# A change to a kernel

A Trainium2 kernel in raw Bass. Each change is traced through the code before it is run; then its result is given, and at the end why.

## The inputs

From the reference program:

~~~python
kernel_name = 'mk_decoder_preln_d1_seqx_r4_d495e4'
~~~

The reference program's inputs, by name, type and shape:

~~~text
x: float32 [2, 1024, 256]
ctx_1024: float32 [2, 154, 256]
fside_Bx16xSxS2_0: float32 [2, 16, 1024, 154]
mask_Bx16xSxS2_bk1: bool [2, 16, 1024, 154]
L0_attn_w_qkv: float32 [256, 768]
L0_attn_w_out: float32 [512, 256]
L0_attn_alpha: float32 [16]
L0_attn_beta: float32 [16]
L0_xattn_Wq: float32 [256, 1024]
L0_xattn_bq: float32 [1024]
L0_xattn_Wk: float32 [256, 1024]
L0_xattn_bk: float32 [1024]
L0_xattn_Wv: float32 [256, 1024]
L0_xattn_bv: float32 [1024]
L0_xattn_Wo: float32 [1024, 256]
L0_xattn_bo: float32 [256]
L0_ffn_gate_w: float32 [8, 256]
L0_ffn_gate_b: float32 [8]
L0_ffn_w1: float32 [8, 256, 352]
L0_ffn_b1: float32 [8, 352]
L0_ffn_w3: float32 [8, 256, 352]
L0_ffn_b3: float32 [8, 352]
L0_ffn_w2: float32 [8, 352, 256]
L0_ffn_b2: float32 [8, 256]
L0_ffn_sw1: float32 [256, 352]
L0_ffn_sb1: float32 [352]
L0_ffn_sw3: float32 [256, 352]
L0_ffn_sb3: float32 [352]
L0_ffn_sw2: float32 [352, 256]
L0_ffn_sb2: float32 [256]
~~~

## The kernel

This version passes the check below. Parts that the changes do not touch are left out, as marked.

~~~python
from contextlib import ExitStack
import numpy as np
import concourse.bass as bass
from concourse import mybir
ALU = mybir.AluOpType
ACT = mybir.ActivationFunctionType
AX = mybir.AxisListType
F32 = mybir.dt.float32
U8 = mybir.dt.uint8
I32 = mybir.dt.int32
U32 = mybir.dt.uint32
P = 128
B = 2
S = 1024
D = 256
N = B * S
NT = N // P
NCH = 4
CT = 512
H = 16
SK = 154
HK = 160
PW = 2 * SK
NE = 8
F = 352
MT = [(0, 128), (128, 128), (256, 96)]
BIG = 3.0e38
RG = 17 * P
NS = (2 * N + NE * (P - 1)) // P
XW = D + 1
XROWS = NE * RG + 7 * P
ZROWS = 2 * N + NE * P + 7 * P
class Engine:
    def __init__(self, sem):
        self.sem, self.count, self.items = sem, 0, []
    def do(self, fn, *waits, sig=True):
        self.items.append((waits, fn, sig))
        self.count += sig
        return (self.sem, self.count)
    def dma(self, sem, total, out, in_, *waits):
        self.items.append((waits, lambda e: e.dma_start(out, in_).then_inc(sem, 16), False))
        return (sem, total)
    def wait(self, *waits):
        self.items.append((waits, None, False))
    def play(self, eng):
        seen = {}
        for waits, fn, sig in self.items:
            for sem, value in waits:
                if seen.get(id(sem), 0) < value:
                    eng.wait_ge(sem, value)
                    seen[id(sem)] = value
            if fn is not None:
                ins = fn(eng)
                if sig:
                    ins.then_inc(self.sem, 1)
def decoder(nc, A, xs, zs, out):
    with ExitStack() as ctx:
        def sb(name, shape, dt=F32):
            return ctx.enter_context(nc.sbuf_tensor(name, shape, dt))
        sems = [0]
        def sem():
            sems[0] += 1
            return ctx.enter_context(nc.semaphore(f"s{sems[0]}"))
        pe, dve, act, pool, sp = (Engine(sem()) for _ in range(5))
        banks = [ctx.enter_context(nc.psum_tensor(f"bank{i}", [P, 512], F32)) for i in range(8)]
        freed = [()] * 8
        turn = [0]
        def bank():
            i = turn[0] % 8
            turn[0] += 1
            return i, banks[i], freed[i]
        x = sb("x", [P, NT, D])
        ident = sb("ident", [P, P])
        ones = sb("ones", [P, P])
        cst = sb("cst", [P, 2])
        xn = sb("xn", [P, 4, XW])
        xnT = sb("xnT", [P, 3, 2, CT])
        st = sb("st", [P, 4, 6])
        mv = sb("mv", [P, 4, 2])
        sd = sb("sd", [P, 4])
        rs = sb("rs", [P, 4])
        dec = sb("dec", [P, 2, 2])
        dec2 = sb("dec2", [P, 2, 2])
        carry = sb("carry", [P, 2, 8])
        wq = sb("wq", [P, 2, 1024])
        wo = sb("wo", [P, 8, D])
        bqk = sb("bqk", [P, 2, 8])
        bq8 = sb("bq8", [P, 8])
        boB = sb("boB", [P, D])
        mx = sb("mx", [P, 4, 4, H])
        gw = sb("gw", [P, 2, NE])
        gbB = sb("gbB", [P, NE])
        iot = sb("iot", [P, NE])
        eoff = sb("eoff", [P, NE])
        slot = sb("slot", [P, NS])
        tokid = sb("tokid", [P, NT, 2], I32)
        b13 = sb("b13", [P, 2, 3])
        sw1 = sb("sw1", [P, 2, F])
        sw3 = sb("sw3", [P, 2, F])
        sw2 = sb("sw2", [P, 3, D])
        hA = sb("hA", [P, 256])
        hZ = sb("hZ", [P, 3, 256])
        lg = sb("lg", [P, 4, NE])
        ga = sb("ga", [P, 4, NE])
        gm = sb("gm", [P, 4])
        o1 = sb("o1", [P, NT, NE])
        o2 = sb("o2", [P, NT, NE])
        gt = sb("gt", [P, 4, NE])
        cnt = sb("cnt", [P, 5, NE])
        posf = sb("posf", [P, 2, 4])
        pos = sb("pos", [P, NCH, 2, 4], I32)
        wsel = sb("wsel", [P, 2, NT])
        nti = sb("nti", [P, NE], I32)
        ntf = sb("ntf", [P, NE])
        end = sb("end", [P, NE])
        se = sb("se", [P, 3, NS])
        sei = sb("sei", [P, 2, NS], I32)
        prow = sb("prow", [P, NE], I32)
        KV = sb("KV", [P, 2 * 8 * PW + 2 * 3 * 8 * P])
        kbd = KV[:, 0:4928].rearrange("p (b j n) -> p b j n", b=B, j=8)
        vbd = KV[:, 4928:11072].rearrange("p (b t j n) -> p b t j n", b=B, t=3, j=8)
        eb = KV[:, 0:NE * 960]
        R3 = sb("R3", [P, 6656])
        wqkv = R3[:, 0:1536].rearrange("p (k n) -> p k n", k=2)
        wout = R3[:, 1536:2560].rearrange("p (k n) -> p k n", k=4)
        wk = R3[:, 2560:4608].rearrange("p (k n) -> p k n", k=2)
        wv = R3[:, 4608:6656].rearrange("p (k n) -> p k n", k=2)
        fs = R3[:, 0:2 * 2464].rearrange("p (s h k) -> p s h k", s=2, h=H)
        mk = R3[:, 4928:4928 + 2 * 616].bitcast(U8).rearrange("p (s h k) -> p s h k", s=2, h=H)
        sb2B = R3[:, 6160:6416]
        tri = R3[:, 6416:6544]
        ew2 = R3[:, 0:NE * 768]
        R2 = sb("R2", [P, 5120])
        ctxT = R2[:, 0:616].rearrange("p (k n) -> p k n", k=2)
        ctxV = R2[:, 616:2152].rearrange("p (k b t n) -> p k b t n", k=2, b=B, t=3)
        bvB = R2[:, 2152:3176]
        sel = R2[:, 3176:3304].rearrange("p (j n) -> p j n", j=4)
        selT = R2[0:32, 3304:3816].rearrange("p (j n) -> p j n", j=4)
        pT = R2[:, 0:3072].rearrange("p (s j t q) -> p s j t q", s=2, j=2, t=3)
        oT = R2[:, 3072:5120].rearrange("p (j q) -> p j q", j=8)
        xsl = R2[:, 0:4 * XW].rearrange("p (s n) -> p s n", s=4)
        xsT = R2[:, 1028:1540].rearrange("p (s k q) -> p s k q", s=2, k=2)
        sA = R2[:, 1540:2244].rearrange("p (s n) -> p s n", s=2)
        sZ = R2[:, 2244:2948].rearrange("p (s n) -> p s n", s=2)
        sT = R2[:, 2948:3716].rearrange("p (s m q) -> p s m q", s=2, m=3)
        cmp_ = R2[:, 4740:4740 + NS * NE].rearrange("p (s n) -> p s n", s=NS)
        sY = R2[:, 3716:4740].rearrange("p (s n) -> p s n", s=4)
        R1 = sb("R1", [P, 12800])
        qb = R1[:, 0:1024].rearrange("p (k n) -> p k n", k=2)
        kb = R1[:, 1024:2048].rearrange("p (k n) -> p k n", k=2)
        kvb = R1[:, 2048:3072].rearrange("p (k n) -> p k n", k=2)
        runs = [R1[:, a:a + 4096].rearrange("p (w j n) -> p w j n", w=2, j=4) for a in (3072, 8704)]
        tmp = R1[:, 7168:8192]
        den = R1[0:32, 8192:8704]
        qT = R1[:, 0:2048].rearrange("p (j n) -> p j n", j=8)
        att = R1[:, 2048:12288].rearrange("p (s h k) -> p s h k", s=4, h=H)
        ew13 = R1[:, 0:NE * 1408]
        zb = R1[:, 0:8192].rearrange("p (c w t n) -> p c w t n", c=NCH, w=2, t=4)
        def load(q, parts, *waits):
            s = sem()
            total = 16 * len(parts)
            for o, i in parts:
                q.dma(s, total, o, i, *waits)
            return (s, total)
        def rows(v, n):
            return v.rearrange("(a n) -> a n", a=1).broadcast_to([P, n])
        xv = A["x"].rearrange("b (t p) d -> p (b t) d", p=P)
        outv = out.rearrange("b (t p) d -> p (b t) d", p=P)
        t_x = [load(sp, [(x[:, 0:4, :], xv[:, 0:4, :])])]
        t_cst = load(act, [(ident[:, :], A["ident"]), (dec[:, :, :], A["decay"]), (cst[:, :], A["cst"]),
                           (sel, A["sel"]), (selT, A["selT"])])
        t_wqkv = load(sp, [(wqkv, A["L0_attn_w_qkv"].rearrange("(k p) n -> p k n", p=P))])
        for c in range(1, NCH):
            t_x.append(load(sp, [(x[:, 4 * c:4 * c + 4, :], xv[:, 4 * c:4 * c + 4, :])]))
        t_ctx = load(act, [(ctxT, A["ctxT"].rearrange("(k p) n -> p k n", p=P)),
                           (R2[:, 616:2152].rearrange("p (k n) -> p k n", k=2),
                            A["ctxV"].rearrange("(k p) n -> p k n", p=P)),
                           (bqk[:, :, :], A["bqk"]), (bvB, rows(A["L0_xattn_bv"], 1024))])
        t_wk = load(sp, [(wk, A["L0_xattn_Wk"].rearrange("(k p) n -> p k n", p=P))])
        t_wv = load(sp, [(wv, A["L0_xattn_Wv"].rearrange("(k p) n -> p k n", p=P))])
        t_wout = load(sp, [(wout, A["L0_attn_w_out"].rearrange("(k p) n -> p k n", p=P))])
        t_wq = load(sp, [(wq[:, :, :], A["L0_xattn_Wq"].rearrange("(k p) n -> p k n", p=P))])
        t_wo = load(sp, [(wo[:, :, :], A["L0_xattn_Wo"].rearrange("(k p) n -> p k n", p=P)),
                         (boB[:, :], rows(A["L0_xattn_bo"], D))])
        t_sm = load(sp, [(gw[:, :, :], A["gateT"]), (gbB[:, :], rows(A["L0_ffn_gate_b"], NE)),
                         (b13[:, :, :], A["b13"]),
                         (iot[:, :], A["iota"]), (eoff[:, :], A["eoff"]),
                         (slot[:, :], A["slot"]), (tokid[:, :, :], A["tokid"]),
                         (sw1[:, :, :], A["L0_ffn_sw1"].rearrange("(k p) n -> p k n", p=P)),
                         (sw3[:, :, :], A["L0_ffn_sw3"].rearrange("(k p) n -> p k n", p=P)),
                         (sw2[:, 0:2, :], A["L0_ffn_sw2"][0:256].rearrange("(k p) n -> p k n", p=P)),
                         (sw2[0:96, 2, :], A["L0_ffn_sw2"][256:352])])
        xs_sem = sem()
        xs_total = [0]
        xp_sem = sem()
        sp.dma(xp_sem, 16, xs[NE * RG:XROWS, :], A["pad"][NE * P:15 * P, :])
        t_kz = pool.do(lambda e: e.memset(kbd, 0.0))
        t_vz = pool.do(lambda e: e.memset(vbd, 0.0))
        t_on = pool.do(lambda e: e.memset(ones[:, :], 1.0))
        t_c0 = pool.do(lambda e: e.memset(cnt[:, 4, :], 0.0))
        xn_free = [()]
        ring = [0]
        xnT_free = [(), (), ()]
        def norm(c, ready):
            for i in range(4):
                t = 4 * c + i
                a = dve.do(lambda e, t=t, i=i: e.bn_stats(st[:, i, :], x[:, t, :]), *ready)
                a = dve.do(lambda e, i=i: e.bn_aggr(mv[:, i, :], st[:, i, :]), a)
            s = act.do(lambda e: e.activation(sd[:, :], mv[:, :, 1], ACT.Sqrt, bias=cst[:, 0:1]), a, t_cst)
            r = dve.do(lambda e: e.reciprocal(rs[:, :], sd[:, :]), s)
            for i in range(4):
                t = 4 * c + i
                a = dve.do(lambda e, t=t, i=i: e.tensor_scalar(xn[:, i, 0:D], x[:, t, :], mv[:, i, 0:1],
                                                                rs[:, i:i + 1], ALU.subtract, ALU.mult),
                           r, *xn_free[0])
            xn_free[0] = ()
            return a
        def turned(a):
            r = ring[0] % 3
            ring[0] += 1
            done = []
            for k in range(2):
                n, ps, fr = bank()
                for i in range(4):
                    w = pe.do(lambda e, ps=ps, i=i, k=k: e.transpose(
                        ps[:, i * P:(i + 1) * P], xn[:, i, k * P:(k + 1) * P], ident[:, :]),
                        a, t_cst, *fr, sig=(i == 3))
                g = act.do(lambda e, ps=ps, k=k, r=r: e.copy(xnT[:, r, k, :], ps[:, :]), w, *xnT_free[r])
                freed[n] = (g,)
                done.append(g)
            xn_free[0] += (w,)
            return r, tuple(done)
        t_d = act.do(lambda e: e.activation(dec2[:, :, :], dec[:, :, :], ACT.Exp, scale=-1.0), t_cst)
        t_d = dve.do(lambda e: e.tensor_scalar(dec2[:, :, :], dec2[:, :, :], 1.0, None, ALU.add), t_d)
# ... lines 235 to 242 left out
        def scan(c, rT):
            r, xT = rT
            run = runs[c % 2]
            def project(blk):
                n, ps, fr = bank()
                for k in range(2):
                    w = pe.do(lambda e, ps=ps, k=k, blk=blk: e.matmul(
                        ps[:, :], wqkv[:, k, blk * P:(blk + 1) * P], xnT[:, r, k, :],
                        start=(k == 0), stop=(k == 1)), *xT, t_wqkv, *fr, sig=(k == 1))
                return n, ps, w
            tk = {}
            for name, first, buf in (("k", 2, kb), ("q", 0, qb)):
                for blk in range(2):
                    n, ps, w = project(first + blk)
                    act.do(lambda e, ps=ps: e.activation(tmp[:, 0:512], ps[:, :], ACT.Exp), w, *tmp_free[0])
                    e2 = act.do(lambda e, ps=ps: e.activation(tmp[:, 512:1024], ps[:, :], ACT.Relu))
# ... lines 259 to 294 left out
        def mixed(c):
# ... lines 296 to 298 left out
            for j in range(4):
                w = pe.do(lambda e, ps=ps, j=j: e.matmul(ps[0:32, :], sel[:, j, :], run[:, 0, j, :],
                                                         start=(j == 0), stop=(j == 3)),
                          qk[0, j], t_cst, *fr, sig=(j == 3))
            d = dve.do(lambda e, ps=ps: e.tensor_scalar(den, ps[0:32, :], 1e-6, None, ALU.max), w, *den_free[0])
            freed[n] = (d,)
            d = dve.do(lambda e: e.reciprocal(den, den), d)
            on = []
            for j in range(4):
# ... lines 308 to 312 left out
                freed[n] = (g,)
                on.append(g)
            den_free[0] = (w,)
            for t in range(4):
                n, ps, fr = bank()
                for j in range(4):
                    w = pe.do(lambda e, ps=ps, j=j, t=t: e.matmul(
                        ps[:, 0:D], run[:, 1, j, t * P:(t + 1) * P], wout[:, j, :],
                        start=(j == 0), stop=(j == 3)), on[j], t_wout, *fr, sig=(j == 3))
                g = dve.do(lambda e, ps=ps, c=c, t=t: e.tensor_tensor(
                    x[:, 4 * c + t, :], ps[:, 0:D], x[:, 4 * c + t, :], ALU.add), w)
# ... lines 324 to 327 left out
        def context():
            t_b = dve.do(lambda e: e.tensor_scalar(bq8[:, :], bqk[:, 0, :], 0.125, None, ALU.mult), t_ctx)
            for j in range(8):
                n, ps, fr = bank()
                for k in range(2):
                    w = pe.do(lambda e, ps=ps, k=k, j=j: e.matmul(
                        ps[:, 0:2 * SK], wk[:, k, j * P:(j + 1) * P], ctxT[:, k, :], start=(k == 0), stop=(k == 1)),
                        t_ctx, t_wk, *fr, sig=(k == 1))
                for b in range(B):
                    for r in range(2):
# ... lines 338 to 342 left out
            for b in range(B):
                for t, segs in enumerate([[(0, 128, 0)], [(0, 32, 0), (32, 64, 1), (64, 128, 1)], [(0, 58, 1)]]):
                    for h in range(2):
                        n, ps, fr = bank()
                        for k in range(2):
                            w = pe.do(lambda e, ps=ps, k=k, b=b, t=t, h=h: e.matmul(
                                ps[:, :], ctxV[:, k, b, t, :], wv[:, k, h * 512:(h + 1) * 512],
                                start=(k == 0), stop=(k == 1)), t_ctx, t_wv, *fr, sig=(k == 1))
                        for lo, hi, r in segs:
                            t_v = dve.do(lambda e, ps=ps, b=b, t=t, h=h, lo=lo, hi=hi, r=r: e.tensor_tensor(
# ... lines 353 to 357 left out
            kv_done.extend([t_b, t_k, t_v, w])
        fs_sem = [sem() for _ in range(2)]
        fs_free = [(), ()]
        att_free = [()] * 4
# ... lines 362 to 364 left out
        def queries(u, rT):
# ... lines 366 to 370 left out
            for j in range(8):
                n, ps, fr = bank()
                for k in range(2):
                    w = pe.do(lambda e, ps=ps, k=k, j=j: e.matmul(
                        ps[:, 0:256], wq[:, k, j * P:(j + 1) * P], xnT[:, r, k, cols], start=(k == 0), stop=(k == 1)),
                        *xT, t_wq, *fr, sig=(k == 1))
                g = act.do(lambda e, ps=ps, j=j: e.activation(qT[:, j, :], ps[:, 0:256], ACT.Identity,
                                                              bias=bq8[:, j:j + 1], scale=0.125),
                           w, kv_done[0], *q_free[0])
                freed[n] = (g,)
            xnT_free[r] = (w,)
            return (g,)
        def fetch(t):
            s = t % 2
            sp.dma(fs_sem[s], 0, fs[:, s, :, :], A["fside"][t], *fs_free[s])
            sp.dma(fs_sem[s], 0, mk[:, s, :, :], A["mask"][t])
        def scores(u, tq):
            for t in (2 * u, 2 * u + 1):
# ... lines 389 to 418 left out
        def scaled(u):
            for t in (2 * u, 2 * u + 1):
                a4 = t % 4
                e1 = probs[t]
                g = dve.do(lambda e, a4=a4: e.reciprocal(mx[:, a4, 3, :], mx[:, a4, 2, :]), e1)
                probs[t] = pool.do(lambda e, a4=a4: e.tensor_tensor(
                    att[:, a4, :, 0:SK], att[:, a4, :, 0:SK],
                    mx[:, a4, 3, :].rearrange("p (h a) -> p h a", a=1).broadcast_to([P, H, SK]), ALU.mult), g, e1)
        pT_free = [(), ()]
        oT_free = [()]
        def values(u):
# ... lines 430 to 432 left out
            def product(jj, s, ev):
                n, ps, fr = bank()
                for i in range(2):
                    for tt, m in enumerate([128, 128, 58]):
                        w2 = pe.do(lambda e, ps=ps, i=i, tt=tt, m=m, jj=jj, s=s: e.matmul(
                            ps[:, i * 256:(i + 1) * 256], vbd[0:m, b, tt, 2 * jj + i, :], pT[0:m, s, i, tt, :],
                            start=(tt == 0), stop=(tt == 2)), *ev, kv_done[2], *fr, sig=(tt == 2))
                pT_free[s] = (w2,)
                g = dve.do(lambda e, ps=ps, jj=jj: e.tensor_copy(
                    oT[:, 2 * jj:2 * jj + 2, :], ps[:, :].rearrange("p (i q) -> p i q", i=2)), w2, *oT_free[0])
                freed[n] = (g,)
                oc.append(g)
            for jj in range(4):
                s = jj % 2
                ev = []
                n2, ps2, fr2 = bank()
                for i in range(2):
                    j = 2 * jj + i
                    n, ps, fr = bank()
                    for tt, (lo, m) in enumerate([(0, 128), (128, 128), (256, 58)]):
                        for q in range(2):
# ... lines 454 to 456 left out
                            w = pe.do(lambda e, o=o, a4=a4, j=j, lo=lo, m=m: e.transpose(
                                o, att[:, a4, 2 * j:2 * j + 2, :].rearrange("p r k -> p (r k)")[:, lo:lo + m],
                                ident[:, :]), probs[2 * u + q], *fr, *fr2, sig=(q == 1))
                        if tt == 1:
                            g = act.do(lambda e, ps=ps, s=s, i=i: e.copy(
                                pT[:, s, i, 0:2, :], ps[:, :].rearrange("p (t q) -> p t q", t=2)), w, *pT_free[s])
                            freed[n] = (g,)
                            ev.append(g)
                g = dve.do(lambda e, ps2=ps2, s=s: e.tensor_copy(
                    pT[0:58, s, :, 2, :], ps2[0:58, :].rearrange("p (i q) -> p i q", i=2)), w, *pT_free[s])
                freed[n2] = (g,)
                ev.append(g)
                if pend:
                    product(*pend)
# ... lines 471 to 474 left out
            for q in range(2):
                t = 2 * u + q
                n, ps, fr = bank()
                for j in range(8):
                    w = pe.do(lambda e, ps=ps, j=j, q=q: e.matmul(
                        ps[:, 0:D], oT[:, j, q * P:(q + 1) * P], wo[:, j, :], start=(j == 0), stop=(j == 7)),
                        oc[j // 2], t_wo, *fr, sig=(j == 7))
                g = dve.do(lambda e, ps=ps, t=t: e.tensor_tensor(x[:, t, :], ps[:, 0:D], x[:, t, :], ALU.add),
                           w, *normed[u])
# ... lines 484 to 486 left out
        def per_token(v):
            return v.rearrange("p (t a) -> p t a", a=1).broadcast_to([P, 4, NE])
        def per_expert(v):
            return v.rearrange("p (a n) -> p a n", a=1).broadcast_to([P, 4, NE])
        def dstep(fn, *waits):
            return dve.do(fn, (dve.sem, dve.count), *waits)
        x3 = {}
        added = {}
        gate_done = {}
        def third(c):
# ... lines 497 to 503 left out
            for i in range(4):
                for k in range(2):
                    w = pe.do(lambda e, ps=ps, k=k, i=i: e.matmul(
                        ps[:, NE * i:NE * i + NE], xnT[:, r, k, i * P:(i + 1) * P], gw[:, k, :],
                        start=(k == 0), stop=(k == 1)), *xT, t_sm, *fr, sig=(k == 1))
            p1, p2 = o1[:, 4 * c:4 * c + 4, :], o2[:, 4 * c:4 * c + 4, :]
            lg4 = ps[:, 0:4 * NE].rearrange("p (t n) -> p t n", t=4)
# ... lines 511 to 534 left out
        def placed(c):
# ... lines 536 to 538 left out
            pe.do(lambda e, ps=ps: e.matmul(ps[:, 0:32], tri, gt2, start=True, stop=True),
                  g, t_s2, *fr, sig=False)
            w = pe.do(lambda e, ps=ps: e.matmul(ps[:, 32:64], ones[:, :], gt2, start=True, stop=True), t_on)
            dstep(lambda e: e.tensor_copy(cnt[:, 0, :], cnt[:, 4, :]), t_c0)
# ... lines 543 to 553 left out
            for k in range(2):
# ... lines 555 to 558 left out
                for i in range(4):
                    pool.items.append(((g, ids), lambda e, i=i, k=k: e.indirect_dma_start(
                        out=xs, out_offset=bass.IndirectOffsetOnAxis(
                            ap=pos[:, c, k, i:i + 1].bitcast(U32), axis=0),
                        in_=xn[:, i, :], in_offset=None).then_inc(xs_sem, 16), False))
            xn_scattered[0] = ((xs_sem, xs_total[0]),)
            xn_free[0] += xn_scattered[0]
# ... lines 566 to 568 left out
        def shared_in(c, half):
# ... lines 570 to 572 left out
            for m, (lo, mw) in enumerate(MT):
                n, ps, fr = bank()
                for q, wm in enumerate((sw1, sw3)):
                    for k in range(2):
                        w = pe.do(lambda e, ps=ps, k=k, wm=wm, lo=lo, mw=mw, q=q: e.matmul(
                            ps[0:mw, q * 256:q * 256 + 256], wm[:, k, lo:lo + mw], xnT[:, r, k, cols],
                            start=(k == 0), stop=(k == 1)), *xT, t_sm, *fr, sig=(q == 1 and k == 1))
                a = act.do(lambda e, ps=ps, m=m, mw=mw: e.activation(
                    hA[0:mw, :], ps[0:mw, 0:256], ACT.Identity, bias=b13[0:mw, 0, m:m + 1]), w, *hA_free[0])
# ... lines 582 to 585 left out
                hA_free[0] = (g,)
                zt.append(act.do(lambda e, m=m, mw=mw: e.activation(
                    hZ[0:mw, m, :], hZ[0:mw, m, :], ACT.Silu), g))
            xnT_free[r] = (w,)
            part[c, half] = zt
        def shared_out(c, half):
            zt = part[c, half]
            for i in range(2):
                t = 4 * c + 2 * half + i
                n, ps, fr = bank()
                for m, (lo, mw) in enumerate(MT):
                    w = pe.do(lambda e, ps=ps, m=m, mw=mw, i=i: e.matmul(
                        ps[:, 0:D], hZ[0:mw, m, i * P:(i + 1) * P], sw2[0:mw, m, :],
                        start=(m == 0), stop=(m == 2)), zt[m], *fr, sig=(m == 2))
                g = dve.do(lambda e, ps=ps, t=t: e.tensor_tensor(x[:, t, :], ps[:, 0:D], x[:, t, :], ALU.add),
                           w, *added[c])
# ... lines 602 to 625 left out
        mixed(3)
        late = early + run_free[1] + den_free[0] + (kv_done[3], kv_done[2])
        t_az = pool.do(lambda e: e.memset(att[:, :, :, SK:HK], 0.0), *late)
        for i in range(4):
            att_free[i] = late + (t_az,)
        fs_free[:] = [late, late]
        pT_free[:] = [late, late]
        oT_free[0] = late
        t_s2 = load(sp, [(sb2B, rows(A["L0_ffn_sb2"], D)), (tri, A["tri"])], *late)
        fetch(0)
        fetch(1)
# ... lines 637 to 654 left out
            if u < 7:
                tq = queries(u + 1, rT)
            if u in fill:
                shared_out(*fill[u])
            if u in (2, 4, 6):
                third(u // 2 - 1)
        values(7)
        third(3)
        shared_in(2, 1)
        shared_out(2, 1)
        placed(3)
        late = att_free[3] + oT_free[0] + pT_free[0] + pT_free[1]
        ew_sem, ew2_sem = sem(), sem()
        for ex in range(NE):
            d = ew2_sem
            sp.dma(d, 0, ew2[:, ex * 768:ex * 768 + 512].rearrange("p (k n) -> p k n", k=2),
                   A["L0_ffn_w2"][ex, 0:256].rearrange("(k p) n -> p k n", p=P), *t_r3)
            sp.dma(d, 0, ew2[0:96, ex * 768 + 512:ex * 768 + 768], A["L0_ffn_w2"][ex, 256:352])
        t_ew2 = (ew2_sem, 256)
        sp.dma(ew_sem, 0, eb, A["ebias"].broadcast_to([P, NE * 960]), *late)
        for ex in range(NE):
            for q, wm in enumerate(("L0_ffn_w1", "L0_ffn_w3")):
                sp.dma(ew_sem, 0, ew13[:, ex * 1408 + q * 704:ex * 1408 + q * 704 + 704].rearrange(
                    "p (k n) -> p k n", k=2), A[wm][ex].rearrange("(k p) n -> p k n", p=P))
        t_ew = (ew_sem, 272)
        n_e = cnt[:, 4, :]
        dstep(lambda e: e.tensor_tensor(ntf[:, :], n_e, eoff[:, :], ALU.add))
        t_pr = dstep(lambda e: e.tensor_copy(prow[:, :], ntf[:, :]))
        dstep(lambda e: e.tensor_scalar(ntf[:, :], n_e, 127.0, None, ALU.add))
        dstep(lambda e: e.tensor_copy(nti[:, :], ntf[:, :]))
        dstep(lambda e: e.tensor_single_scalar(nti[:, :], nti[:, :], 7, ALU.logical_shift_right))
        dstep(lambda e: e.tensor_copy(ntf[:, :], nti[:, :]))
        dstep(lambda e: e.tensor_tensor_scan(end[:, :], ones[:, 0:NE], ntf[:, :], 0.0, ALU.mult, ALU.add))
        def by_slot(v):
            return v.rearrange("p (s a) -> p s a", a=1).broadcast_to([P, NS, NE])
        def by_end(v):
            return v.rearrange("p (a n) -> p a n", a=1).broadcast_to([P, NS, NE])
        dstep(lambda e: e.tensor_tensor(cmp_[:, :, :], by_slot(slot[:, :]), by_end(end[:, :]), ALU.is_ge))
        dstep(lambda e: e.tensor_reduce(se[:, 0, :], cmp_[:, :, :], AX.X, ALU.add))
        dstep(lambda e: e.tensor_tensor(cmp_[:, :, :], cmp_[:, :, :], by_end(end[:, :]), ALU.mult))
        dstep(lambda e: e.tensor_reduce(se[:, 1, :], cmp_[:, :, :], AX.X, ALU.max))
        dstep(lambda e: e.tensor_tensor(se[:, 1, :], slot[:, :], se[:, 1, :], ALU.subtract))
        dstep(lambda e: e.tensor_scalar(se[:, 1, :], se[:, 1, :], float(P), None, ALU.mult))
        dstep(lambda e: e.scalar_tensor_tensor(out=se[:, 1, :], in0=se[:, 0, :], scalar=float(RG), in1=se[:, 1, :],
                                               op0=ALU.mult, op1=ALU.add))
        dstep(lambda e: e.tensor_scalar(se[:, 0, :], se[:, 0, :], float(NE - 1), None, ALU.min))
        t_sl = dstep(lambda e: e.tensor_copy(sei[:, :, :], se[:, 0:2, :]))
        shared_in(3, 0)
        shared_out(3, 0)
        shared_in(3, 1)
        shared_out(3, 1)
        def pad(ex):
            def go(e):
                v = e.value_load(prow[0:1, ex:ex + 1], min_val=ex * RG, max_val=ex * RG + N)
                return e.dma_start(xs[bass.ds(v, P), :], A["pad"][ex * P:(ex + 1) * P, :]).then_inc(xp_sem, 16)
            return go
        for ex in range(NE):
            sp.items.append(((t_pr,), pad(ex), False))
        t_xs = (xs_sem, xs_total[0])
        t_xp = (xp_sem, 16 + 16 * NE)
        xl_sem = [sem() for _ in range(4)]
        z_sem = sem()
        z_total = [0]
        xsl_free = [late] * 4
        xsT_free = [late] * 2
        sA_free = [late] * 2
        sT_free = [late] * 2
        sY_free = [late] * 4
        w_reg, b_reg = {}, {}
        def read(s):
            def go(e):
                v = e.value_load(sei[0:1, 1, s:s + 1], min_val=0, max_val=XROWS - P)
                return e.dma_start(xsl[:, s % 4, :], xs[bass.ds(v, P), :]).then_inc(xl_sem[s % 4], 16)
            sp.items.append(((t_sl, t_xs, t_xp, *xsl_free[s % 4]), go, False))
            return (xl_sem[s % 4], 16 * (s // 4 + 1))
        hid = {}
        def first(s):
            tx = read(s)
            i2 = s % 2
            n, ps, fr = bank()
            for k in range(2):
                w = pe.do(lambda e, ps=ps, k=k: e.transpose(ps[:, k * P:(k + 1) * P],
                                                            xsl[:, s % 4, k * P:(k + 1) * P], ident[:, :]),
                          tx, *fr, sig=(k == 1))
            g = act.do(lambda e, ps=ps: e.copy(xsT[:, i2, :, :], ps[:, 0:256].rearrange("p (k q) -> p k q", k=2)),
                       w, *xsT_free[i2])
            freed[n] = (g,)
            def pick(e):
                w_reg[s] = e.value_load(sei[0:1, 0, s:s + 1], min_val=0, max_val=NE - 1)
            def pickb(e):
                b_reg[s] = e.value_load(sei[0:1, 0, s:s + 1], min_val=0, max_val=NE - 1)
            pe.items.append(((t_sl,), pick, False))
            dve.items.append(((t_sl,), pickb, False))
            ws = []
            for q in range(2):
                n, ps, fr = bank()
                for k in range(2):
                    w = pe.do(lambda e, ps=ps, k=k, q=q: e.matmul(
                        ps[:, 0:F], xsT[:, i2, k, :], ew13[:, bass.ds(w_reg[s] * 1408 + q * 704 + k * F, F)],
                        start=(k == 0), stop=(k == 1)), g, t_ew, *fr, sig=(k == 1))
                ws.append((n, ps, w))
            xsT_free[i2] = (w,)
            n, ps, w = ws[0]
            a = dve.do(lambda e, ps=ps: e.tensor_tensor(sA[:, i2, :], ps[:, 0:F], eb[:, bass.ds(b_reg[s] * 960, F)],
                                                        ALU.add), w, t_ew, *sA_free[i2])
            freed[n] = (a,)
            n, ps, w = ws[1]
            z = dve.do(lambda e, ps=ps: e.tensor_tensor(sZ[:, i2, :], ps[:, 0:F],
                                                        eb[:, bass.ds(b_reg[s] * 960 + F, F)], ALU.add), w)
            freed[n] = (z,)
            z = dve.do(lambda e: e.tensor_tensor(sZ[:, i2, :], sZ[:, i2, :], sA[:, i2, :], ALU.mult), a, z)
            hid[s] = act.do(lambda e: e.activation(sZ[:, i2, :], sZ[:, i2, :], ACT.Silu), z)
        def second(s):
            i2 = s % 2
            n, ps, fr = bank()
            for m, (lo, mw) in enumerate(MT):
                w = pe.do(lambda e, ps=ps, m=m, lo=lo, mw=mw: e.transpose(
                    ps[0:mw, m * P:(m + 1) * P], sZ[:, i2, lo:lo + mw], ident[:, :]), hid[s], *fr, sig=(m == 2))
            sA_free[i2] = (w,)
            act.do(lambda e, ps=ps: e.copy(sT[:, i2, 0:2, :], ps[:, 0:256].rearrange("p (m q) -> p m q", m=2)),
                   w, *sT_free[i2])
            g = act.do(lambda e, ps=ps: e.copy(sT[0:96, i2, 2, :], ps[0:96, 256:384]))
            freed[n] = (g,)
            n, ps, fr = bank()
            for m, (lo, mw) in enumerate(MT):
                w = pe.do(lambda e, ps=ps, m=m, mw=mw: e.matmul(
                    ps[:, 0:D], sT[0:mw, i2, m, :], ew2[0:mw, bass.ds(w_reg[s] * 768 + m * D, D)],
                    start=(m == 0), stop=(m == 2)), g, t_ew2, *fr, sig=(m == 2))
            sT_free[i2] = (w,)
            g = dve.do(lambda e, ps=ps: e.tensor_tensor(sY[:, s % 4, :], ps[:, 0:D],
                                                        eb[:, bass.ds(b_reg[s] * 960 + 2 * F, D)], ALU.add),
                       w, *sY_free[s % 4])
            freed[n] = (g,)
            pool.items.append(((g,), lambda e: e.indirect_dma_start(
                out=zs, out_offset=bass.IndirectOffsetOnAxis(ap=xsl[:, s % 4, D:D + 1].bitcast(U32), axis=0),
                in_=sY[:, s % 4, :], in_offset=None).then_inc(zr_sem[s % 4], 16), False))
            done = (zr_sem[s % 4], 16 * (s // 4 + 1))
            sY_free[s % 4] = (done,)
            xsl_free[s % 4] = (done,)
            return w
        zr_sem = [sem() for _ in range(4)]
        for s in range(NS + 1):
            if s < NS:
                first(s)
            if s >= 1:
                w = second(s - 1)
        all_z = tuple((zr_sem[i], 16 * len(range(i, NS, 4))) for i in range(4))
        zv = zs[0:2 * N, :].rearrange("(w c t p) n -> p c w t n", w=2, c=NCH, p=P)
        o_sem = sem()
        for c in range(NCH):
            zc = sem()
            for k in range(2):
                sp.dma(zc, 32, zb[:, c, k, :, :], zv[:, c, k, :, :], w, *all_z)
            for i in range(4):
                t = 4 * c + i
                for k in range(2):
                    g = dve.do(lambda e, t=t, k=k, i=i, c=c: e.scalar_tensor_tensor(
                        out=x[:, t, :], in0=zb[:, c, k, i, :], scalar=wsel[:, k, t:t + 1], in1=x[:, t, :],
                        op0=ALU.mult, op1=ALU.add), (zc, 32), *([(dve.sem, dve.count)] if k else [t_x[c]]))
            act.dma(o_sem, 0, outv[:, 4 * c:4 * c + 4, :], x[:, 4 * c:4 * c + 4, :], g)
        act.wait((o_sem, 16 * NCH))
        block = ctx.enter_context(nc.Block())
        @block.sync
        def _(eng):
            sp.play(eng)
        @block.scalar
        def _(eng):
            act.play(eng)
        @block.gpsimd
        def _(eng):
            pool.play(eng)
        @block.vector
        def _(eng):
            dve.play(eng)
        @block.tensor
        def _(eng):
            pe.play(eng)
def layout(inputs):
    a = {k: np.ascontiguousarray(v) for k, v in inputs.items()}
    o = {k: a[k] for k in ("x", "L0_attn_w_qkv", "L0_attn_w_out", "L0_xattn_Wq", "L0_xattn_Wk", "L0_xattn_Wv",
                           "L0_xattn_Wo", "L0_xattn_bv", "L0_xattn_bo", "L0_ffn_gate_b", "L0_ffn_w1", "L0_ffn_w3",
                           "L0_ffn_w2", "L0_ffn_sw1", "L0_ffn_sw3", "L0_ffn_sw2", "L0_ffn_sb2")}
    ctx = a["ctx_1024"]
    o["ctxT"] = np.ascontiguousarray(ctx.reshape(B * SK, D).T)
    cv = np.zeros((D, B, 3, P), ctx.dtype)
    for b in range(B):
        t = ctx[b].T
        cv[:, b, 0, :] = t[:, 0:128]
        cv[:, b, 1, 0:26] = t[:, 128:154]
        cv[:, b, 1, 32:128] = t[:, 0:96]
        cv[:, b, 2, 0:58] = t[:, 96:154]
    o["ctxV"] = cv.reshape(D, B * 3 * P)
    o["fside"] = np.ascontiguousarray(
        a["fside_Bx16xSxS2_0"].reshape(B, H, 8, P, SK).transpose(0, 2, 3, 1, 4)).reshape(NT, P, H, SK)
    o["mask"] = np.ascontiguousarray(
        a["mask_Bx16xSxS2_bk1"].reshape(B, H, 8, P, SK).transpose(0, 2, 3, 1, 4)).reshape(NT, P, H, SK)
    ab = np.stack([a["L0_attn_alpha"], a["L0_attn_beta"]])
    o["decay"] = np.ascontiguousarray(np.repeat(ab, 16, axis=1).reshape(2, 2, P).transpose(2, 0, 1))
    bqk = np.stack([a["L0_xattn_bq"], a["L0_xattn_bk"]])
    o["bqk"] = np.ascontiguousarray(bqk.reshape(2, 8, P).transpose(2, 0, 1))
    o["gateT"] = np.ascontiguousarray(a["L0_ffn_gate_w"].T.reshape(2, P, NE).transpose(1, 0, 2))
    b13 = np.zeros((2, 384), np.float32)
    b13[0, 0:F], b13[1, 0:F] = a["L0_ffn_sb1"], a["L0_ffn_sb3"]
    o["b13"] = np.ascontiguousarray(b13.reshape(2, 3, P).transpose(2, 0, 1))
    sel = np.zeros((P, 4, 32), np.float32)
    for j in range(4):
# ... lines 861 to 863 left out
    o["selT"] = np.ascontiguousarray(sel.transpose(2, 1, 0))
    o["ident"] = np.eye(P, dtype=np.float32)
    o["cst"] = np.full((P, 2), 1e-5, np.float32)
    o["tri"] = np.triu(np.ones((P, P), np.float32), 1)
    o["eoff"] = np.tile(np.arange(NE).astype(np.float32) * RG, (P, 1))
    o["slot"] = np.tile(np.arange(NS).astype(np.float32), (P, 1))
    tok = np.arange(N, dtype=np.int32).reshape(NT, P).T
    o["tokid"] = np.ascontiguousarray(np.stack([tok, tok + N], 2))
    pad = np.zeros((15 * P, XW), np.float32)
    pad.view(np.int32)[:, D] = 2 * N + np.arange(15 * P, dtype=np.int32)
    o["pad"] = pad
# ... lines 875 to 877 left out
    o["iota"] = np.tile(np.arange(8, 0, -1).astype(np.float32), (P, 1))
    return o
def kernel(**inputs):
    import concourse.bacc as _bacc
    from concourse.bass_utils import run_bass_kernel_spmd as _run
    nc = _bacc.Bacc("TRN2", target_bir_lowering=False, num_devices=1)
    arrays, aps = {}, {}
    for name, a in layout(inputs).items():
        arrays[f"in_{name}_dram"] = a
        aps[name] = nc.dram_tensor(f"in_{name}_dram", a.shape, mybir.dt.from_np(a.dtype), kind="ExternalInput").ap()
    out = nc.dram_tensor("out_0_dram", (B, S, D), F32, kind="ExternalOutput").ap()
    xs = nc.dram_tensor("xs_dram", (XROWS, XW), F32, kind="Internal").ap()
    zs = nc.dram_tensor("zs_dram", (ZROWS, D), F32, kind="Internal").ap()
    decoder(nc, aps, xs, zs, out)
    r = _run(nc, [arrays], core_ids=[0])
    return r.results[0]["out_0_dram"]
~~~

## The check

Each version is built for the chip and then run in the instruction-level simulator with its race detector on. The run must end, and the outputs must be finite and agree with the reference within bounds. A version can fail by a data race, a semaphore race, a deadlock, NaN or inf, wrong values, a read of memory that it has not written, or a refusal by the build. The simulator fills memory that was never written with NaN and refuses most reads of bytes that still belong to an earlier tile.

## Change 1, to the kernel above

~~~diff
--- before.py
+++ after.py
@@ -138,13 +138,12 @@
         selT = R2[0:32, 3304:3816].rearrange("p (j n) -> p j n", j=4)
         pT = R2[:, 0:3072].rearrange("p (s j t q) -> p s j t q", s=2, j=2, t=3)
         oT = R2[:, 3072:5120].rearrange("p (j q) -> p j q", j=8)
-        xsl = R2[:, 0:4 * XW].rearrange("p (s n) -> p s n", s=4)
-        xsT = R2[:, 1028:1540].rearrange("p (s k q) -> p s k q", s=2, k=2)
-        sA = R2[:, 1540:2244].rearrange("p (s n) -> p s n", s=2)
-        sZ = R2[:, 2244:2948].rearrange("p (s n) -> p s n", s=2)
-        sT = R2[:, 2948:3716].rearrange("p (s m q) -> p s m q", s=2, m=3)
-        cmp_ = R2[:, 4740:4740 + NS * NE].rearrange("p (s n) -> p s n", s=NS)
-        sY = R2[:, 3716:4740].rearrange("p (s n) -> p s n", s=4)
+        xsl = R2[:, 0:6 * XW].rearrange("p (s n) -> p s n", s=6)
+        xsT = R2[:, 1542:2054].rearrange("p (s k q) -> p s k q", s=2, k=2)
+        sA = R2[:, 2054:2758].rearrange("p (s n) -> p s n", s=2)
+        sZ = R2[:, 2758:3462].rearrange("p (s n) -> p s n", s=2)
+        sT = R2[:, 3462:4230].rearrange("p (s m q) -> p s m q", s=2, m=3)
+        cmp_ = R2[:, 4230:4230 + NS * NE].rearrange("p (s n) -> p s n", s=NS)
         R1 = sb("R1", [P, 12800])
         qb = R1[:, 0:1024].rearrange("p (k n) -> p k n", k=2)
         kb = R1[:, 1024:2048].rearrange("p (k n) -> p k n", k=2)
@@ -155,6 +154,7 @@
         qT = R1[:, 0:2048].rearrange("p (j n) -> p j n", j=8)
         att = R1[:, 2048:12288].rearrange("p (s h k) -> p s h k", s=4, h=H)
         ew13 = R1[:, 0:NE * 1408]
+        sY = R1[:, 11264:12288].rearrange("p (s n) -> p s n", s=4)
         zb = R1[:, 0:8192].rearrange("p (c w t n) -> p c w t n", c=NCH, w=2, t=4)
         def load(q, parts, *waits):
             s = sem()
@@ -712,33 +712,33 @@
             sp.items.append(((t_pr,), pad(ex), False))
         t_xs = (xs_sem, xs_total[0])
         t_xp = (xp_sem, 16 + 16 * NE)
-        xl_sem = [sem() for _ in range(4)]
-        z_sem = sem()
-        z_total = [0]
-        xsl_free = [late] * 4
+        xl_sem = [sem() for _ in range(6)]
+        zr_sem = [sem() for _ in range(4)]
+        xsl_free = [late] * 6
         xsT_free = [late] * 2
         sA_free = [late] * 2
         sT_free = [late] * 2
         sY_free = [late] * 4
         w_reg, b_reg = {}, {}
+        flip, hid, hidT = {}, {}, {}
         def read(s):
             def go(e):
                 v = e.value_load(sei[0:1, 1, s:s + 1], min_val=0, max_val=XROWS - P)
-                return e.dma_start(xsl[:, s % 4, :], xs[bass.ds(v, P), :]).then_inc(xl_sem[s % 4], 16)
-            sp.items.append(((t_sl, t_xs, t_xp, *xsl_free[s % 4]), go, False))
-            return (xl_sem[s % 4], 16 * (s // 4 + 1))
-        hid = {}
-        def first(s):
-            tx = read(s)
+                return e.dma_start(xsl[:, s % 6, :], xs[bass.ds(v, P), :]).then_inc(xl_sem[s % 6], 16)
+            sp.items.append(((t_sl, t_xs, t_xp, *xsl_free[s % 6]), go, False))
+        def rows_turned(s):
             i2 = s % 2
             n, ps, fr = bank()
             for k in range(2):
                 w = pe.do(lambda e, ps=ps, k=k: e.transpose(ps[:, k * P:(k + 1) * P],
-                                                            xsl[:, s % 4, k * P:(k + 1) * P], ident[:, :]),
-                          tx, *fr, sig=(k == 1))
+                                                            xsl[:, s % 6, k * P:(k + 1) * P], ident[:, :]),
+                          (xl_sem[s % 6], 16 * (s // 6 + 1)), *fr, sig=(k == 1))
             g = act.do(lambda e, ps=ps: e.copy(xsT[:, i2, :, :], ps[:, 0:256].rearrange("p (k q) -> p k q", k=2)),
                        w, *xsT_free[i2])
             freed[n] = (g,)
+            flip[s] = g
+        def hidden(s):
+            i2 = s % 2
             def pick(e):
                 w_reg[s] = e.value_load(sei[0:1, 0, s:s + 1], min_val=0, max_val=NE - 1)
             def pickb(e):
@@ -751,7 +751,7 @@
                 for k in range(2):
                     w = pe.do(lambda e, ps=ps, k=k, q=q: e.matmul(
                         ps[:, 0:F], xsT[:, i2, k, :], ew13[:, bass.ds(w_reg[s] * 1408 + q * 704 + k * F, F)],
-                        start=(k == 0), stop=(k == 1)), g, t_ew, *fr, sig=(k == 1))
+                        start=(k == 0), stop=(k == 1)), flip[s], t_ew, *fr, sig=(k == 1))
                 ws.append((n, ps, w))
             xsT_free[i2] = (w,)
             n, ps, w = ws[0]
@@ -764,7 +764,7 @@
             freed[n] = (z,)
             z = dve.do(lambda e: e.tensor_tensor(sZ[:, i2, :], sZ[:, i2, :], sA[:, i2, :], ALU.mult), a, z)
             hid[s] = act.do(lambda e: e.activation(sZ[:, i2, :], sZ[:, i2, :], ACT.Silu), z)
-        def second(s):
+        def hidden_turned(s):
             i2 = s % 2
             n, ps, fr = bank()
             for m, (lo, mw) in enumerate(MT):
@@ -775,29 +775,40 @@
                    w, *sT_free[i2])
             g = act.do(lambda e, ps=ps: e.copy(sT[0:96, i2, 2, :], ps[0:96, 256:384]))
             freed[n] = (g,)
+            hidT[s] = g
+        def results(s):
+            i2 = s % 2
             n, ps, fr = bank()
             for m, (lo, mw) in enumerate(MT):
                 w = pe.do(lambda e, ps=ps, m=m, mw=mw: e.matmul(
                     ps[:, 0:D], sT[0:mw, i2, m, :], ew2[0:mw, bass.ds(w_reg[s] * 768 + m * D, D)],
-                    start=(m == 0), stop=(m == 2)), g, t_ew2, *fr, sig=(m == 2))
+                    start=(m == 0), stop=(m == 2)), hidT[s], t_ew2, *fr, sig=(m == 2))
             sT_free[i2] = (w,)
             g = dve.do(lambda e, ps=ps: e.tensor_tensor(sY[:, s % 4, :], ps[:, 0:D],
                                                         eb[:, bass.ds(b_reg[s] * 960 + 2 * F, D)], ALU.add),
                        w, *sY_free[s % 4])
             freed[n] = (g,)
             pool.items.append(((g,), lambda e: e.indirect_dma_start(
-                out=zs, out_offset=bass.IndirectOffsetOnAxis(ap=xsl[:, s % 4, D:D + 1].bitcast(U32), axis=0),
+                out=zs, out_offset=bass.IndirectOffsetOnAxis(ap=xsl[:, s % 6, D:D + 1].bitcast(U32), axis=0),
                 in_=sY[:, s % 4, :], in_offset=None).then_inc(zr_sem[s % 4], 16), False))
             done = (zr_sem[s % 4], 16 * (s // 4 + 1))
             sY_free[s % 4] = (done,)
-            xsl_free[s % 4] = (done,)
+            xsl_free[s % 6] = (done,)
             return w
-        zr_sem = [sem() for _ in range(4)]
-        for s in range(NS + 1):
+        for s in range(4):
+            read(s)
+        rows_turned(0)
+        for s in range(NS + 2):
+            if s + 4 < NS:
+                read(s + 4)
+            if s + 1 < NS:
+                rows_turned(s + 1)
             if s < NS:
-                first(s)
-            if s >= 1:
-                w = second(s - 1)
+                hidden(s)
+            if 1 <= s <= NS:
+                hidden_turned(s - 1)
+            if s >= 2:
+                w = results(s - 2)
         all_z = tuple((zr_sem[i], 16 * len(range(i, NS, 4))) for i in range(4))
         zv = zs[0:2 * N, :].rearrange("(w c t p) n -> p c w t n", w=2, c=NCH, p=P)
         o_sem = sem()
~~~

### Trace

1. The diff, in order.
   - R2 views: `xsl` grows to 6 slots, `xsT`, `sA`, `sZ`, `sT` and `cmp_` move, and `sY` leaves R2.
   - R1: `sY` now lies at columns 11264:12288.
   - Setup: `xl_sem` has 6 semaphores, `z_sem` and `z_total` go, `zr_sem` moves up, `xsl_free` has 6 entries, and `flip` and `hidT` are new.
   - `read(s)`: slot and semaphore index become `s % 6`, and it returns nothing.
   - `first` splits into `rows_turned` and `hidden`; `second` splits into `hidden_turned` and `results`.
   - The loop: four reads ahead, then `read(s + 4)`, `rows_turned(s + 1)`, `hidden(s)`, `hidden_turned(s - 1)`, `results(s - 2)`.

2. R2 sums. `XW` is 257, so `xsl` is 0:1542, `xsT` 1542:2054, `sA` 2054:2758, `sZ` 2758:3462 and `sT` 3462:4230. `NS` = (4096 + 8·127)//128 = 39, so `cmp_` is 4230:4542, inside 5120. The views are disjoint from each other.

3. Does `cmp_` overwrite live `oT` bytes? Columns 4230:4542 are `oT` columns 1158:1470, so j = 4 and 5. `cmp_` is written by the Vector engine with `dstep`, which waits for that engine's own count only. Before it, `values(7)` puts `x[:, t, :]` additions on the same queue, each waiting for `w` of the output products, and those products read every j of `oT`. The queue has therefore passed that wait when `cmp_` is written. This closes by `w, *normed[u]`.

4. Does `sY` in R1 meet other data? `ew13` ends at 8·1408 = 11264, so it touches `sY` but does not overlap. `zb` ends at 8192. The earlier owner is `att` slot 3, at 2048 + 3·2560 = 9728 to 12288. The first four `sY` writes wait for `late`, which contains `att_free[3]`. The assignment in `values` is left out, but `ew13` loads over the same slot under the same tuple. Nothing printed opposes it.

5. Two-slot rings under the new order.
   - `xsT`: `rows_turned(s + 1)` in trip s needs `hidden(s - 1)`, traced in trip s − 1, so `xsT_free` is current.
   - `sZ` and `sA`: `hidden(s)` needs `hidden_turned(s - 2)`, traced in trip s − 1, which set `sA_free`; the `sZ` write follows on the same queue.
   - `sT`: `hidden_turned(s - 1)` needs `results(s - 3)`, traced in trip s − 1.
   - `sY`: four slots, and `results(s - 2)` waits for the scatter of tile s − 6.
   All of these are current when they are consulted.

6. PSUM. Each function takes banks and sets `freed[n]` before it ends. `hidden` takes two and frees both. A trip takes five banks, so every reuse of a bank sees a completed `freed` entry. Registers: `w_reg[s]` is set in `hidden(s)` on the tensor queue and used by `results(s)` two trips later, so three values are live there, and each is made before its use. Bounds at the end: trip 40 runs `results(38)` only, so `w` is the last product and `all_z` counts 39 scatters.

7. `xsl` ring, the remaining place. The waits of a read are captured when it is traced: `sp.items.append(((t_sl, t_xs, t_xp, *xsl_free[s % 6]), go, False))`. The entry is replaced only by `xsl_free[s % 6] = (done,)` in `results(s)`. Question: is the entry already replaced when `read(s + 4)` is traced?
   - Before the loop: reads 0 to 3 use slots 0 to 3 with `late`.
   - Trip 0: `read(4)`, slot 4, `late`. Trip 1: `read(5)`, slot 5, `late`.
   - Trip 2: `read(6)`, slot 0. `results(0)` is traced at the end of trip 2, after this read. So `xsl_free[0]` still holds `late`.
   - Trip 3: `read(7)`, slot 1, `results(1)` also comes later in that trip, so `late` again.
   - Trip 8: `read(12)`, slot 0. The entry is from `results(0)`, while tile 6 occupies the slot and `results(6)` comes at the end of trip 8. The read waits for tile 0's scatter, not tile 6's.
   - Trip 34: `read(38)`, slot 2. The entry is tile 26's, while tile 32 is the occupant.
   In general `read(s + 4)` shares its slot with tile s − 2, whose `results` is the last call of the same trip. The entry is one generation old on every reuse.

8. Could another wait on the SP queue order `read(6)` after tile 0? The items from `read(0)` up to it are reads 0 to 5, with `t_sl`, `t_xs`, `t_xp` and `late` only. `value_load` reads `sei`, which depends on none of the tile work. Nothing on SP waits for `xl_sem[0]`, for the transposes of `rows_turned(0)`, or for `zr_sem[0]`. The reads 0 to 11 can be issued one after another with no wait for the tiles. So `read(6)` writes slot 0 unordered with three accesses: the write of `read(0)`, the transposes of `xsl[:, 0, ...]`, and the scatter's read of its row ids at `xsl[:, s % 6, D:D + 1]`. The Trainium skill states that two DMAs on one engine and queue are not ordered in their writes, and that only the completion semaphore orders them. Sharing the SP queue therefore does not close it.

9. Does the semaphore also lose its meaning? `read(0)` and `read(6)` both add 16 to `xl_sem[0]`, and `rows_turned(0)` waits for 16. With both in flight, the increments of tile 6 can help to meet that wait. The Trainium skill warns of just this with two DMAs in flight on one semaphore. It is a second fault of the same cause. The overlapping write of `read(6)` lands before its increment, and it also conflicts with the later id read, which has no ordering either.

10. Weighing. The R1 and R2 moves, the two-slot rings, banks and tail counts hold on the printed lines. The six-slot ring does not: from the seventh read on, a slot is refilled without waiting for the tile in it, whatever the schedule. The first conflict expected is over the bytes of slot 0 between `read(6)` and tile 0's accesses, so a data race is forecast. A semaphore race on `xl_sem[0]` from the same missing wait is the nearest alternative, and wrong ids in the scatter would be the consequence if neither were caught.

Verdict before the run: it fails with a data race (chance of passing: 3 in 100).

### Result

The version failed with a data race.

~~~text
RaceCondition: Single-core race (core 0)
WRITE(R2) without proper synchronization with prior op WRITE(R2) that updates s26 to 16, but this WRITE only waited on s26 >= 0. Both are SDMA packets (numbered per (queue, engine) ring, over the whole run, in the order their producers registered them): prior is packets on HWDGE queue of SP (qSPDynamicHW) engines 0,1,2,3,4,5,6,7,8,9,10,11,12,13,14,15 (#98 on engine 0); current is packets on HWDGE queue of SP (qSPDynamicHW) engines 0,1,2,3,4,5,6,7,8,9,10,11,12,13,14,15 (#104 on engine 0): same ring (engine 0), but no packet from #98 up to (not including) #104 carries DMB or WB, and a bit on the [cut]
Prior Instruction I-293 :  SP DMACopy out=[dt.float32@R2_set:[[5120, 128], [1, 257]], R64[SP_bcreg0_lo:SP_bcreg0_hi]] in=[dt.float32@xs_dram_set:R[SP_tmp_291][[257, 128], [1, 257]], R64[SP_bcreg0_lo:SP_bcreg0_hi]] queue=qSPDynamicHW mode=Copy oob_is_err=True cce_op=AluOpType.bypass single_packet=False ant_dge_precooked=True  update:S[s26]+=16
Current Instruction I-377 :  SP DMACopy out=[dt.float32@R2_set:[[5120, 128], [1, 257]], R64[SP_bcreg0_lo:SP_bcreg0_hi]] in=[dt.float32@xs_dram_set:R[SP_tmp_375][[257, 128], [1, 257]], R64[SP_bcreg0_lo:SP_bcreg0_hi]] queue=qSPDynamicHW mode=Copy oob_is_err=True cce_op=AluOpType.bypass single_packet=False ant_dge_precooked=True  update:S[s26]+=16
~~~

## Trying a fix

Step 7 found this fault: R2 is slot 0 of `xsl`, s26 is `xl_sem[0]`, I-293 (#98) is `read(0)` and I-377 (#104) is `read(6)`, whose "s26 >= 0" shows no wait on tile 0. Tracing each read after `results(s - 2)` supplies the current entry.

~~~diff
--- before.py
+++ after.py
@@ -800,6 +800,4 @@
         rows_turned(0)
         for s in range(NS + 2):
-            if s + 4 < NS:
-                read(s + 4)
             if s + 1 < NS:
                 rows_turned(s + 1)
@@ -810,4 +808,6 @@
             if s >= 2:
                 w = results(s - 2)
+            if s + 4 < NS:
+                read(s + 4)
         all_z = tuple((zr_sem[i], 16 * len(range(i, NS, 4))) for i in range(4))
         zv = zs[0:2 * N, :].rearrange("(w c t p) n -> p c w t n", w=2, c=NCH, p=P)
~~~

Now `read(6)` takes the scatter of tile 0 from `xsl_free[0]`, and `read(38)` that of tile 32. That scatter follows the wait in `rows_turned`, so `xl_sem` increments are ordered too. `rows_turned(s + 1)` needs a read traced in trip s - 3 or before the loop, so no cycle appears. Slots and counts stay unchanged. The remaining risk is a second fault in the moved `sY`, whose `att_free[3]` rests on left-out lines. Chance of passing: 90 in 100.

The patched version passed the check.

The pass supports step 7's cause, and moving the reads cures the fault: a refill now waits for the scatter of the tile in its slot. The patched version was not run on a chip. It gives up only the unordered refill; six slots and four reads ahead stay. Putting `read(s + 3)` first in the trip, after three reads before the loop, would be the same cure: `results(s - 3)` is traced one trip earlier, and the SP queue gets the same reads in the same order with the same waits.

## Why change 1 failed

The deciding rule is on a skill page on DMA: two DMAs of one queue are not ordered in their writes, and only a wait on a completion semaphore orders them. Before the change `second(s - 4)` was traced three trips before `read(s)`, so the copied entry was current. A chip would be harmed too: the refill can replace rows, or the ids in column `D`, before the transposes and scatter use them (not run).

The trace in hindsight. The forecast was right, and step 7 decided it. Step 8 is false where it says "Nothing on SP waits for `xl_sem[0]`, for the transposes of `rows_turned(0)`, or for `zr_sem[0]`": `read(12)` waits for `zr_sem[0]` at 16, as step 7 itself implies, and the `zb` loads wait for `all_z`. It holds for all that stands ahead of `read(6)`. The second fault of step 9, two reads in flight on `xl_sem[0]`, is gone from the patched version as well, since the scatter wait implies that the earlier load was seen. Step 4 rested partly on a left-out line of `values`; the pass of the patched version, with the same layout, supports it in the simulator.

To carry over. When prefetches are hoisted in a loop whose waits are captured as the code is traced, check that the call that updates the slot's free entry comes before the refill in trace order, and try the first reuse by hand.
